# Layer 0 dense stage: one PSUM pair per node group takes its own-node term from VectorE instead of TensorE

A Trainium2 kernel in raw Bass, reviewed for correctness before it was run.

## The reference

~~~python
import numpy as np
import jax
import jax.numpy as jnp
def _softmax(x, axis=-1):
    return jax.nn.softmax(x, axis=axis)
def _gelu(x):
    return jax.nn.gelu(x, approximate=True)
def _silu(x):
    return jax.nn.silu(x)
def _sigmoid(x):
    return jax.nn.sigmoid(x)
def _layernorm(x, axis=-1, eps=1e-05):
    m = jnp.mean(x, axis=axis, keepdims=True)
    v = jnp.var(x, axis=axis, keepdims=True)
    return (x - m) / jnp.sqrt(v + eps)
def _scatter_add(tgt, idx, src, axis=0):
    return tgt.at[idx].add(src)
def _segment_sum(src, seg, n):
    return jax.ops.segment_sum(src, seg, n)
kernel_name = 'mk_gnn_resnorm_d2_gnn_r8_15daa0'
def setup_inputs(seed: int=0):
    np.random.seed(seed)
    _w = jnp.asarray
    def _rec_inputs():
        import jax
        import jax.numpy as jnp
        _gk = jax.random.key(seed)
        x = -0.0002117 + 1 * jax.random.normal(jax.random.fold_in(_gk, 1), (12500, 256), jnp.float32)
        src = jax.random.randint(jax.random.fold_in(_gk, 2), (200000,), 0, 12500, jnp.int32)
        dst = jax.random.randint(jax.random.fold_in(_gk, 3), (200000,), 0, 12500, jnp.int32)
        _o = jnp.argsort(dst, stable=True)
        src = src[_o]
        dst = dst[_o]
        edge_weight = jax.random.uniform(jax.random.fold_in(_gk, 12), (200000,), jnp.float32, 0.0, 0.999998)
        return (x, src, dst, edge_weight)
    x, src, dst, edge_weight = _rec_inputs()
    def _L0_gnn_setup():
        import jax, jax.numpy as jnp
        import numpy as np
        N, D_DIM, K, R = (12500, 256, 4, 16)
        E_RAND = 200000
        ETA, LAM, C = (0.5, 0.1, 0.5)
        key = jax.random.key(seed)
        k1, k2, k3, k4 = jax.random.split(key, 4)
        Z = jax.random.normal(k1, (N, D_DIM), jnp.float32)
        U = jax.random.normal(k2, (K, D_DIM, R), jnp.float32) / np.float32(np.sqrt(D_DIM))
        Dmat = jax.random.normal(k3, (D_DIM, D_DIM), jnp.float32) / np.float32(np.sqrt(D_DIM))
        head_w = jnp.ones((K,), jnp.float32) / K
        rnd = jax.random.randint(k4, (2, E_RAND), 0, N)
        loops = jnp.stack([jnp.arange(N), jnp.arange(N)])
        edge_index = jnp.concatenate([rnd, loops], axis=1)
        return {'Z': Z, 'U': U, 'Dmat': Dmat, 'head_w': head_w, 'edge_index': edge_index}
    _L0_gnn_all = _L0_gnn_setup()
    _L0_gnn_in = {k: v for k, v in _L0_gnn_all.items() if k in ('U', 'Dmat', 'head_w')}
    del _L0_gnn_all
    def _L1_gnn_setup():
        import jax, jax.numpy as jnp
        import numpy as np
        N = 12500
        E = 37500
        D = 256
        def _mean_aggregate(x, edge_index, num_nodes):
            src, dst = (edge_index[0], edge_index[1])
            msgs = x[src]
            summed = jax.ops.segment_sum(msgs, dst, num_segments=num_nodes)
            counts = jax.ops.segment_sum(jnp.ones((edge_index.shape[1],), x.dtype), dst, num_segments=num_nodes)
            return summed / jnp.maximum(counts, 1.0)[:, None]
        key = jax.random.key(seed)
        k1, k2, k3, k4, k5, k6 = jax.random.split(key, 6)
        x = jax.random.normal(k1, (N, D), dtype=jnp.float32)
        edge_index = jax.random.randint(k2, (2, E), 0, N, dtype=jnp.int64)
        edge_weight = jax.random.uniform(k3, (E,), dtype=jnp.float32)
        lim = 1.0 / np.sqrt(D)
        W_l = jax.random.uniform(k4, (D, D), dtype=jnp.float32, minval=-lim, maxval=lim)
        b_l = jax.random.uniform(k5, (D,), dtype=jnp.float32, minval=-lim, maxval=lim)
        W_r = jax.random.uniform(k6, (D, D), dtype=jnp.float32, minval=-lim, maxval=lim)
        return {'x': x, 'edge_index': edge_index, 'edge_weight': edge_weight, 'W_l': W_l, 'b_l': b_l, 'W_r': W_r}
    _L1_gnn_all = _L1_gnn_setup()
    _L1_gnn_in = {k: v for k, v in _L1_gnn_all.items() if k in ('W_l', 'b_l', 'W_r')}
    del _L1_gnn_all
    return {'x': x, 'src': src, 'dst': dst, 'edge_weight': edge_weight, 'L0_gnn_U': _L0_gnn_in['U'], 'L0_gnn_Dmat': _L0_gnn_in['Dmat'], 'L0_gnn_head_w': _L0_gnn_in['head_w'], 'L1_gnn_W_l': _L1_gnn_in['W_l'], 'L1_gnn_b_l': _L1_gnn_in['b_l'], 'L1_gnn_W_r': _L1_gnn_in['W_r']}
def reference(x, src, dst, edge_weight, L0_gnn_U, L0_gnn_Dmat, L0_gnn_head_w, L1_gnn_W_l, L1_gnn_b_l, L1_gnn_W_r):
    import jax
    import jax.numpy as jnp
    def _L0_gnn_ref(Z, U, Dmat, head_w, edge_index):
        import jax, jax.numpy as jnp
        import numpy as np
        N, D_DIM, K, R = (12500, 256, 4, 16)
        E_RAND = 200000
        ETA, LAM, C = (0.5, 0.1, 0.5)
        src, dst = (edge_index[0], edge_index[1])
        scale = np.float32(np.sqrt(R))
        ZU = jnp.einsum('nd,kdr->knr', Z, U)
        zs = ZU[:, src, :]
        zd = ZU[:, dst, :]
        logits = (zs * zd).sum(-1) / scale
        seg_max = jax.vmap(lambda l: jax.ops.segment_max(l, dst, num_segments=N))(logits)
        exp_l = jnp.exp(logits - seg_max[:, dst])
        seg_sum = jax.vmap(lambda e: jax.ops.segment_sum(e, dst, num_segments=N))(exp_l)
        alpha = exp_l / (seg_sum[:, dst] + 1e-16)
        weighted = alpha[..., None] * zs
        agg = jax.vmap(lambda w_: jax.ops.segment_sum(w_, dst, num_segments=N))(weighted)
        w = jax.nn.softmax(head_w)
        ssa = jnp.einsum('k,knr,kdr->nd', w, agg, U)
        Z_half = (1.0 - C) * Z + C * ssa
        DZ = Z_half @ Dmat.T
        residual = Z_half - DZ @ Dmat
        grad_step = Z_half + ETA * (residual @ Dmat)
        return jax.nn.relu(grad_step - ETA * LAM)
    def _L1_gnn_ref(x, edge_index, edge_weight, W_l, b_l, W_r):
        import jax, jax.numpy as jnp
        import numpy as np
        N = 12500
        E = 37500
        D = 256
        def _mean_aggregate(x, edge_index, num_nodes):
            src, dst = (edge_index[0], edge_index[1])
            msgs = x[src]
            summed = jax.ops.segment_sum(msgs, dst, num_segments=num_nodes)
            counts = jax.ops.segment_sum(jnp.ones((edge_index.shape[1],), x.dtype), dst, num_segments=num_nodes)
            return summed / jnp.maximum(counts, 1.0)[:, None]
        h = x
        agg = _mean_aggregate(x, edge_index, x.shape[0])
        out = agg @ W_l.T + b_l
        out = out + x @ W_r.T
        out = jax.nn.relu(out)
        return out + h
    edge_index = jnp.stack([src, dst])
    x = _layernorm(x + _L0_gnn_ref(x, L0_gnn_U, L0_gnn_Dmat, L0_gnn_head_w, edge_index), axis=-1)
    x = _layernorm(x + _L1_gnn_ref(x, edge_index, edge_weight, L1_gnn_W_l, L1_gnn_b_l, L1_gnn_W_r), axis=-1)
    return x
_drawn_inputs = setup_inputs
def setup_inputs(seed=0):
    import zlib
    import numpy as np
    out = dict(_drawn_inputs(seed))
    spreads = {'L0_gnn_head_w': (0.25, 0.6)}
    factors = {'L0_gnn_U': 3.195, 'L1_gnn_b_l': 4.6}
    for name, (base, spread) in spreads.items():
        noise = np.random.default_rng([zlib.crc32(name.encode()), seed]).standard_normal(out[name].shape)
        drawn = base * np.exp(spread * noise) if base else spread * noise
        out[name] = jnp.asarray(drawn.astype(out[name].dtype))
    for name, factor in factors.items():
        out[name] = (out[name] * factor).astype(out[name].dtype)
    return out
~~~

## The kernel before

This version passed the check below.

Parts that the change does not touch are left out, as marked.

~~~python
from contextlib import ExitStack
import concourse.bass as bass
from concourse import mybir
P = 128
ALU = mybir.AluOpType
ACT = mybir.ActivationFunctionType
AX_X = mybir.AxisListType.X
F32 = mybir.dt.float32
I32 = mybir.dt.int32
U32 = mybir.dt.uint32
ETA, LAM = 0.5, 0.1
STEP = ETA * LAM
MIX = 0.5
LOWEST = -1.0e38
OUT_OF_RANGE = float(1 << 20)
BF16 = mybir.dt.bfloat16
def wait(engine, semaphore, count):
    if not isinstance(count, int) or count > 0:
        engine.wait_ge(semaphore, count)
def rounds(engine, n, body):
    body(0)
    with engine.Fori(1, n) as i:
        body(i)
def gnn_kernel(nc, x, src, dst, U, Dmat, head_w, W_l, b_l, W_r, out):
    N, D = x.shape
    E, = src.shape
    H, _, R = U.shape
    F = H * R
    KD = D // P
    NB = -(-N // P)
    GB = 7
    NG = NB // GB
    GN = GB * P
    NQ = -(-GB // 2)
    PAIRS = [range(2 * q, min(2 * q + 2, GB)) for q in range(NQ)]
    NP = NB * P
    TAIL = N - (NB - 1) * P
    C = 34
    NCH = 46
    COLS = C * NCH
    EP = COLS * P
    ELAST = E - COLS * (P - 1)
    ROW = F + 2 * H
    FW = 64
    NF = E // FW
    FP = 125
    FQ = NF // FP
    S1 = 3
    CA = 24
    GC = 4
    NGC = -(-C // GC)
    LOOK = S1 * C
    NZ = 4
    assert FP * FQ == NF and FQ * FW <= C * F and CA % GC == 0 and NGC % 2 == 1 and C % GC == 2 and NG * GB == NB and NG % 2 == 0 and NCH % 2 == 0 and NG < NCH // S1 and 0 < ELAST <= COLS and NF * FW == E
    assert E <= EP and D == 2 * P
    zu_rows = nc.dram_tensor("zu_rows", (NP, F), F32, kind="Internal").ap()
    z_at_start = nc.dram_tensor("z_at_start", (EP + NP, F), F32, kind="Internal").ap()
    rows0 = nc.dram_tensor("rows0", (EP, ROW), F32, kind="Internal").ap()
    x1 = nc.dram_tensor("x1", (NP, D), F32, kind="Internal").ap()
    rows1 = nc.dram_tensor("rows1", (EP, D), F32, kind="Internal").ap()
    own = [nc.dram_tensor(f"own{k}", (NP, D), F32, kind="Internal").ap() for k in range(2)]
    with ExitStack() as ctx:
        def sb(name, shape, dt=F32):
            return ctx.enter_context(nc.sbuf_tensor("sb_" + name, shape, dt))
        def bank(name, n=1):
            return ctx.enter_context(nc.psum_tensor("ps_" + name, [P, n * 512], F32))
        def sem(name):
            return ctx.enter_context(nc.semaphore(name))
        def sems(name, n):
            return [sem(f"{name}{i}") for i in range(n)]
        big = sb("big", [P, S1 * C * D])
        slot1 = [big[:, s * C * D:(s + 1) * C * D].rearrange("p (c f) -> p c f", f=D) for s in range(S1)]
        at = [0]
        def in_big(words):
            at[0] += words
            assert at[0] <= S1 * C * D
            return big[:, at[0] - words:at[0]]
        regA = in_big(4 * C * F)
        dst_i = regA[:, 2 * C * F:2 * C * F + COLS + 2].bitcast(I32)
        zero = regA[:, C * F:2 * C * F]
        zs = [regA[:, s * C * F:(s + 1) * C * F].rearrange("p (c f) -> p c f", f=F) for s in range(2)]
        zd = [regA[:, (2 + s) * C * F:(3 + s) * C * F].rearrange("p (c f) -> p c f", f=F) for s in range(2)]
        zu = in_big(NB * F).rearrange("p (b f) -> p b f", f=F)
        fence = regA[0:FP, 3 * C * F:3 * C * F + FQ * FW].bitcast(I32).rearrange("p (c j) -> p c j", j=FW)
        hot_lo = in_big(FQ * P // 2)[0:FP, :].bitcast(BF16).rearrange("p (c j) -> p c j", j=P)
        hot_hi = in_big(FQ * NB // 2)[0:FP, :].bitcast(BF16).rearrange("p (c j) -> p c j", j=NB)
        rows0_words = in_big(2 * C * ROW)
        row0 = [rows0_words[:, s * C * ROW:(s + 1) * C * ROW].rearrange("p (c f) -> p c f", f=ROW) for s in range(2)]
        col_i = rows0_words[:, 0:COLS].bitcast(I32)
        same, ends = (rows0_words[:, k * COLS:(k + 1) * COLS] for k in (1, 2))
        Wraw = in_big(2 * KD * D).rearrange("p (w k n) -> p w k n", w=2, k=KD)
        Dm = in_big(KD * D).rearrange("p (k n) -> p k n", k=KD)
        DtD = in_big(KD * D).rearrange("p (k n) -> p k n", k=KD)
        yg = [big[:, s * GB * D:(s + 1) * GB * D].rearrange("p (b f) -> p b f", f=D) for s in range(2)]
        aggn = [big[:, 2 * GB * D + s * GB * F:2 * GB * D + (s + 1) * GB * F].rearrange("p (b f) -> p b f", f=F)
                for s in range(2)]
# ... lines 97 to 122 left out
        M = sb("M", [P, KD, D])
        G = sb("G", [F, D])
        WT = sb("WT", [P, 2, KD, D])
# ... lines 126 to 151 left out
        keepc = sb("keepc", [P, C])
        mx = [sb(f"mx{s}", [P, H, C + 1]) for s in range(2)]
        ex_sb = sb("ex_sb", [P, H, C])
        rec = sb("rec", [P, GB, H])
        stats = [sb(f"stats{s}", [P, GB, 6]) for s in range(2)]
        mv = [sb(f"mv{s}", [P, GB, 2]) for s in range(2)]
        rstd = [sb(f"rstd{s}", [P, GB]) for s in range(2)]
        shiftm = [sb(f"shiftm{s}", [P, GB]) for s in range(2)]
        got = scratch[:, 0:D]
        T0 = bank("T0")
        O0 = bank("O0")
        E0 = bank("E0")
        V0 = bank("V0", 5)
        T = [T0[:, :], E0[:, :]]
        O = [O0[:, :], V0[:, 0:512]]
        B = [V0[:, 512:1024], V0[:, 1024:1536]]
        Q = [V0[:, 1536:2048], V0[:, 2048:2560]]
        zd_full = V0[:, 0:C * F].rearrange("p (c f) -> p c f", f=F)
        at_small = C * F
        kp_ps = V0[:, at_small:at_small + C]
        kneg = V0[:, at_small + C:at_small + 2 * C]
        zcar = V0[:, at_small + 2 * C:at_small + 2 * C + F]
        zhead = V0[:, at_small + 2 * C + F:at_small + 2 * C + 2 * F]
        assert at_small + 2 * C + 2 * F <= 5 * 512
        ex = E0[:, 0:2 * H * C].rearrange("p (a h c) -> p a h c", a=2, h=H)
        def sums_at(j):
            at = (j // GC) % 2 * GC * D + j % GC * D if j < (NGC - 1) * GC else 2 * GC * D + j % GC * D
            return V0[:, at:at + D]
        car = E0[:, 0:D]
        T_of = [t.rearrange("p (j f) -> p j f", f=D) for t in T + Q]
        O_of = [t.rearrange("p (j f) -> p j f", f=D) for t in O + B]
        pads_set = sem("pads_set"); zero_set = sem("zero_set"); zero_filled = sems("zero_filled", NZ)
        fences_loaded = sem("fences_loaded"); edges_loaded = sem("edges_loaded"); edge_ends = sem("edge_ends")
        weights_loaded = sem("weights_loaded"); u_loaded = sem("u_loaded"); iotas_done = sem("iotas_done"); consts_done = sem("consts_done")
        xg_loaded = sems("xg_loaded", 2); xg_used = sems("xg_used", 2)
        xt_made = sem("xt_made"); xt_copied = sem("xt_copied"); zu_made = sem("zu_made"); zu_copied = sem("zu_copied")
        zu_stored = sem("zu_stored"); dve_step = sem("dve_step")
        hot_made = sem("hot_made"); hist_made = sem("hist_made"); hist_scanned = sem("hist_scanned")
        rows_counted = sem("rows_counted"); row_step = sem("row_step"); rows_known = sem("rows_known")
        found_rows = sems("found_rows", 2)
        first_known = sem("first_known"); next_made = sem("next_made"); nodes_known = sem("nodes_known"); z_scattered = sem("z_scattered")
        zcar_loaded = sem("zcar_loaded")
        w_pe = sem("w_pe"); w_dve = sem("w_dve"); w_exp = sem("w_exp")
        idx_ready = sems("idx_ready", 2); zs_gathered = sems("zs_gathered", 2)
        zd_loaded = sems("zd_loaded", 2); zd_used = sems("zd_used", 2)
        zd_filled = sem("zd_filled"); zcar_saved = sem("zcar_saved"); product_done = sem("product_done")
        kneg_done = sem("kneg_done"); kp_copied = sem("kp_copied"); mcar_done = sem("mcar_done"); max_done = sem("max_done")
        diff_done = sem("diff_done"); exp_done = sem("exp_done"); exp_sb_done = sem("exp_sb_done"); weights_read = sem("weights_read"); max_stored = sem("max_stored")
        restart_added = sem("restart_added"); weighted = sem("weighted")
        sums_done = sems("sums_done", 2); scar_saved = sem("scar_saved"); rows0_stored = sems("rows0_stored", 2)
        mend_pe = sem("mend_pe"); mend_dve = sem("mend_dve"); mend_act = sem("mend_act"); mend_dma = sem("mend_dma")
        zd_begun = sem("zd_begun"); head_made = sem("head_made"); sums_begun = sem("sums_begun")
        bg_loaded = sems("bg_loaded", 2); bg_turned = sems("bg_turned", 2); bg_copied = sems("bg_copied", 2)
        bg_made = sems("bg_made", 2); bg_out = sems("bg_out", 2); bg_done = sems("bg_done", 2)
        bg_stored = sems("bg_stored", 2)
        def slot_sems(name):
            return [sems(f"{name}{layer}_", 2) for layer in range(2)]
        n_gathered = slot_sems("n_gathered"); n_loaded = slot_sems("n_loaded"); n_stored = slot_sems("n_stored")
        agg_step = sem("agg_step"); n_idx = sems("n_idx", 2); n_scaled = sem("n_scaled"); n_turned = sems("n_turned", 2)
        n_copied = sems("n_copied", 2); n_made = sems("n_made", 2); n_taken = sems("n_taken", 2)
        n_summed = sems("n_summed", 2); n_stats = sems("n_stats", 2); n_mv = sems("n_mv", 2)
        n_std = sems("n_std", 2); n_inv = sems("n_inv", 2); n_rstd = sems("n_rstd", 2); n_normed = sems("n_normed", 2)
        idx1_ready = sems("idx1_ready", S1); r_gathered = [sems(f"r_gathered{k}_", S1) for k in range(2)]
        keepc_made = sem("keepc_made"); col_summed = sem("col_summed"); col_copied = sem("col_copied")
        r_stored = sems("r_stored", S1); car1_saved = sem("car1_saved")
        DA = 15
        NW = 5
        gate = sem("gate")
        block = ctx.enter_context(nc.Block())
        def edge_cols(dram, c):
            return dram.rearrange("(p c) f -> p c f", p=P)[:, bass.ds(c * C, C), :]
        def blocks(dram, g, first_block, n):
            return dram[bass.ds((g * GB + first_block) * P, n * P), :].rearrange("(b p) f -> p b f", p=P)
        def node_group(dram, g):
            return blocks(dram, g, 0, GB)
        @block.sync
        def _(sp):
            for a, b in ((0, 112), (112, FP)):
                sp.dma_start(fence[a:b], dst[a * FQ * FW:b * FQ * FW].rearrange("(p c j) -> p c j", c=FQ, j=FW)
                             ).then_inc(fences_loaded, 16)
            def load_weights():
                sp.dma_start(Dm[:, :, :], Dmat.rearrange("(k p) n -> p k n", p=P)).then_inc(weights_loaded, 16)
                sp.dma_start(Wraw[:, 0, :, :], W_l.rearrange("(k p) n -> p k n", p=P)).then_inc(weights_loaded, 16)
                sp.dma_start(Wraw[:, 1, :, :], W_r.rearrange("(k p) n -> p k n", p=P)).then_inc(weights_loaded, 16)
                sp.dma_start(bias[:, :], b_l.rearrange("(a n) -> a n", a=1)).then_inc(weights_loaded, 16)
                sp.dma_start(hw[:, 0, :], head_w.rearrange("(a n) -> a n", a=1).broadcast_to([F, H])
                           ).then_inc(weights_loaded, 16)
            EVEN = 112
            def load_edges():
                whole_d = dst[0:COLS * (P - 1)].rearrange("(p c) -> p c", c=COLS)
                whole_s = src[0:COLS * (P - 1)].rearrange("(p c) -> p c", c=COLS)
                sp.wait_ge(pads_set, 3)
                for a, b in ((0, EVEN), (EVEN, P - 1)):
                    sp.dma_start(dst_i[a:b, 1:COLS + 1], whole_d[a:b]).then_inc(edges_loaded, 16)
                    sp.dma_start(src_i[a:b, 0:COLS], whole_s[a:b]).then_inc(edges_loaded, 16)
                sp.dma_start(dst_i[P - 1:P, 1:ELAST + 1],
                             dst[COLS * (P - 1):E].rearrange("(p c) -> p c", p=1)).then_inc(edges_loaded, 16)
                sp.dma_start(src_i[P - 1:P, 0:ELAST],
                             src[COLS * (P - 1):E].rearrange("(p c) -> p c", p=1)).then_inc(edges_loaded, 16)
            def load_group(to, dram, g, done, rows=P):
                sp.dma_start(to[:, 0:GB - 1, :], blocks(dram, g, 0, GB - 1)).then_inc(done, 16)
                sp.dma_start(to[0:rows, GB - 1, :], dram[bass.ds((g * GB + GB - 1) * P, rows), :]
                             ).then_inc(done, 16)
            def load_x(i, s, rows=P):
                wait(sp, xg_used[s], i)
                load_group(xg[s], x, 2 * i + s, xg_loaded[s], rows)
            def store_zu(i, s):
                sp.wait_ge(zu_copied, 2 * i + s + 1)
                sp.dma_start(node_group(zu_rows, 2 * i + s), zu[:, bass.ds((2 * i + s) * GB, GB), :]
                             ).then_inc(zu_stored, 16)
            load_x(0, 0)
            load_x(0, 1)
            load_edges()
            with sp.Fori(1, NG // 2 - 1) as i:
                for s in range(2):
                    load_x(i, s)
                for s in range(2):
# ... lines 269 to 300 left out
            def node_in(layer, i, s, rows=P):
                g = 2 * i + s
                wait(sp, n_made[0] if layer == 0 else n_summed[1], NQ * (g - 1))
                sp.dma_start(yg[s], node_group(own[layer], g)).then_inc(n_loaded[layer][s], 16)
                if layer == 0:
                    wait(sp, n_summed[0], NQ * (g - 1))
# ... lines 307 to 342 left out
        def _(pool):
# ... lines 344 to 381 left out
            for q in range(NZ):
                pool.wait_ge(zero_filled[q], 16 * len(range(q, NCH, NZ)))
            for b in range(NB):
                pool.indirect_dma_start(z_at_start, bass.IndirectOffsetOnAxis(ap=scat_i[:, b:b + 1].bitcast(U32), axis=0),
# ... lines 386 to 400 left out
            def node_gathers(layer):
                def body(i):
                    for s in range(2):
                        g = 2 * i + s
                        pool.wait_ge(n_idx[layer], g + 1)
                        wait(pool, n_scaled if layer == 0 else n_turned[1], g - 1 if layer == 0 else NQ * (g - 1))
                        pool.sem_inc(gate, 1)
                        for b in range(GB):
# ... lines 409 to 434 left out
        def _(pe):
# ... lines 436 to 446 left out
            def project(i):
                if isinstance(i, int):
                    pe.wait_ge(u_loaded, 16 * H)
                for n in range(2 * NQ + 1):
# ... lines 451 to 455 left out
                    if n < 2 * NQ:
                        s, q = n // NQ, n % NQ
                        if q == 0:
                            pe.wait_ge(xg_loaded[s], 32 * (i + 1))
                        for j, b in enumerate(PAIRS[q]):
                            for k in range(KD):
                                mm = pe.transpose(T[n % 2][:, j * D + k * P:j * D + (k + 1) * P],
                                                  xg[s][:, b, k * P:(k + 1) * P], ident[:, :])
                        mm.then_inc(xt_made, 1)
                    if n > 0:
# ... lines 466 to 468 left out
                        pe.wait_ge(xt_copied, 2 * NQ * i + m + 1)
                        for j, b in enumerate(PAIRS[q]):
                            for k in range(KD):
                                mm = pe.matmul(B[s][:, b * F:(b + 1) * F],
# ... lines 473 to 480 left out
            for m in range(KD):
                for k in range(KD):
                    if m == 0 and k == 0:
                        pe.wait_ge(weights_loaded, 16 * NW)
                    mm = pe.matmul(O[0][:, m * D:(m + 1) * D], Dm[:, k, m * P:(m + 1) * P], Dm[:, k, :],
# ... lines 486 to 504 left out
            mm.then_inc(w_pe, 1)
            def background(layer):
                right_of = M if layer == 0 else WT[:, 1]
                def body(g):
                    pe.wait_ge(bg_loaded[layer], 32 * (g + 1))
                    for b in range(GB + 1):
                        if b < GB:
                            wait(pe, bg_copied[layer], GB * g + b)
                            for k in range(KD):
                                mm = pe.transpose(T[0][:, k * P:(k + 1) * P], xg[0][:, b, k * P:(k + 1) * P],
                                                  ident[:, :])
                            mm.then_inc(bg_turned[layer], 1)
                        if b > 0:
                            m = b - 1
                            o = O[0][:, 0:D]
                            wait(pe, bg_out[layer], GB * g + m)
                            if layer == 1:
                                pe.matmul(o, ones_row[:, :], bias[:, :], start=True, stop=False)
                            pe.wait_ge(bg_copied[layer], GB * g + m + 1)
                            for k in range(KD):
                                mm = pe.matmul(o, tileT[m % 2][:, k * P:(k + 1) * P], right_of[:, k, :],
                                               start=(layer == 0 and k == 0), stop=(k == KD - 1))
                            mm.then_inc(bg_made[layer], 1)
                rounds(pe, NG, body)
            pe.wait_ge(w_dve, 9 + 2 * KD)
            background(0)
            pe.wait_ge(mend_dve, 5)
            for k in range(4):
                mm = pe.transpose(T[0][0:F, k * P:(k + 1) * P], scratch[:, 512 + k * F:512 + (k + 1) * F], ident[:, :])
            mm.then_inc(mend_pe, 1)
            pe.wait_ge(mend_dve, 10)
            for k in range(3):
                mm = pe.transpose(T[1][:, k * F:(k + 1) * F], scratch[0:F, 1024 + k * (P + 1):1024 + k * (P + 1) + P],
                                  ident[0:F, 0:F])
            mm.then_inc(mend_pe, 1)
            def dense(layer):
                parts = 1 if layer == 0 else KD
                width = F if layer == 0 else P
                def body(i):
                    for s in range(2):
                        g = 2 * i + s
                        pe.wait_ge(n_scaled if layer == 0 else n_gathered[1][s],
                                   g + 1 if layer == 0 else 16 * GB * (i + 1))
                        for q in range(NQ):
                            wait(pe, n_copied[layer], NQ * (g - 1) + q + 1)
                            pe.sem_inc(gate, 1)
                            of = aggn[s] if layer == 0 else ng1[s]
                            for j, b in enumerate(PAIRS[q]):
                                for k in range(parts):
                                    mm = pe.transpose(T_of[q][0:width, j, k * P:(k + 1) * P],
                                                      of[:, b, k * width:(k + 1) * width], ident[:, :])
                            mm.then_inc(n_turned[layer], 1)
                        for q in range(NQ):
                            wait(pe, n_taken[layer], NQ * (g - 1) + q + 1)
                            if layer == 0 and q == 0:
                                pe.wait_ge(n_loaded[layer][s], 48 * (i + 1))
                            pe.wait_ge(n_copied[layer], NQ * g + q + 1)
                            for j, b in enumerate(PAIRS[q]):
                                if layer == 0:
                                    pe.matmul(O_of[q][:, j, :], ident[:, :], yg[s][:, b, :], start=True, stop=False)
                                for k in range(parts):
                                    mm = pe.matmul(O_of[q][:, j, :], turned[q][0:width, j, k * P:(k + 1) * P],
                                                   G[:, :] if layer == 0 else WT[:, 0, k, :],
                                                   start=(layer == 1 and k == 0), stop=(k == parts - 1))
                            mm.then_inc(n_made[layer], 1)
                rounds(pe, NG // 2, body)
            dense(0)
            background(1)
            pe.wait_ge(mend_dve, DA + 4)
            for k in range(KD):
                mm = pe.transpose(T[0][:, k * P:(k + 1) * P], scratch[:, 512 + k * P:512 + (k + 1) * P], ident[:, :])
            mm = pe.transpose(T[0][:, KD * P:(KD + 1) * P], scratch[:, 512 + KD * P:512 + (KD + 1) * P], ident[:, :])
            mm.then_inc(mend_pe, 1)
            pe.wait_ge(mend_dve, DA + 8)
            for k in range(KD):
                mm = pe.transpose(T[1][:, k * P:(k + 1) * P], scratch[:, 1024 + k * (P + 1):1024 + k * (P + 1) + P],
                                  ident[:, :])
            mm.then_inc(mend_pe, 1)
            dense(1)
        @block.scalar
        def _(act):
            for h in range(H):
                act.dma_start(Uc[:, :, h * R:(h + 1) * R], U[h].rearrange("(k p) r -> p k r", p=P)
                              ).then_inc(u_loaded, 16)
            z_flat = z_at_start[0:EP, :].rearrange("(p a) f -> p (a f)", p=P)
            def fill(k, q):
                wait(act, zero_filled[q], 16 * k)
                act.dma_start(z_flat[:, bass.ds((NZ * k + q) * C * F, C * F)], zero).then_inc(zero_filled[q], 16)
            act.wait_ge(zero_set, 1)
            def project(i):
                for s in range(2):
                    for q in range(NQ):
                        if q % 2 == 0:
                            fill(i, 2 * s + q // 2)
                        n, width = s * NQ + q, len(PAIRS[q]) * D
                        act.wait_ge(xt_made, 2 * NQ * i + n + 1)
                        act.copy(tileT[n % 2][:, 0:width], T[n % 2][:, 0:width]).then_inc(xt_copied, 1)
                    act.sem_inc(xg_used[s], 1)
                    act.wait_ge(zu_made, 2 * i + s + 1)
                    act.copy(zu[:, bass.ds((2 * i + s) * GB, GB), :],
                             B[s][:, 0:GB * F].rearrange("p (b f) -> p b f", f=F)).then_inc(zu_copied, 1)
            rounds(act, NG // 2, project)
            act.wait_ge(edges_loaded, 16 * 6)
            for s in range(2):
                act.copy(idx[s][:, :], src_i[:, s * C:(s + 1) * C]).then_inc(idx_ready[s], 1)
            for k in range(NG // 2, -(-NCH // NZ)):
                for q in range(min(NZ, NCH - NZ * k)):
                    fill(k, q)
            act.wait_ge(w_dve, 8)
            act.activation(hw[:, 1, :], hw[:, 0, :], ACT.Exp, bias=hws[:, 0:1]).then_inc(w_exp, 1)
            def background_step(layer, g, b):
                if b < GB:
                    act.wait_ge(bg_turned[layer], GB * g + b + 1)
                    act.copy(tileT[b % 2][:, 0:KD * P], T[0][:, 0:KD * P]).then_inc(bg_copied[layer], 1)
                if b == 0:
                    wait(act, bg_stored[layer], 16 * g)
                else:
                    act.wait_ge(bg_made[layer], GB * g + b)
                    to, o = hg[0][:, b - 1, :], O[0][:, 0:D]
                    ins = act.activation(to, o, ACT.Identity, bias=neg_step[:, 0:1]) if layer == 0 else act.copy(to, o)
                    ins.then_inc(bg_out[layer], 1)
                if b == GB:
# ... lines 627 to 631 left out
            def weights_of_edges(i, with_background):
                for s in range(2):
# ... lines 634 to 647 left out
                    act.copy(idx[s][:, :], src_i[:, bass.ds((2 * i + s + 2) * C, C)]).then_inc(idx_ready[s], 1)
                    if with_background and s == 0:
                        background(0, i)
            weights_of_edges(0, True)
# ... lines 652 to 662 left out
            def node_groups(layer):
# ... lines 664 to 683 left out
                def body(i):
                    for s in range(2):
                        g = 2 * i + s
                        there = not isinstance(i, int) or i > 0
                        if there:
                            std(i - 1, s)
                        for q in range(NQ):
                            act.wait_ge(n_turned[layer], NQ * g + q + 1)
                            wait(act, n_made[layer], NQ * (g - 1) + q + 1)
                            n = len(PAIRS[q])
                            act.copy(turned[q][0:part, 0:n, 0:width], T_of[q][0:part, 0:n, 0:width]
                                     ).then_inc(n_copied[layer], 1)
                            if there and q > 0:
                                for b in PAIRS[q - 1]:
                                    norm(i - 1, s, b)
                        if there:
# ... lines 700 to 702 left out
                for s in range(2):
                    std(NG // 2 - 1, s)
                    for b in range(GB):
                        norm(NG // 2 - 1, s, b)
                    store(NG // 2 - 1, s, rows=P if layer == 0 or s == 0 else TAIL)
            node_groups(0)
            def keep_sums(i, s, with_background):
                c = S1 * i + s
                for g in range(NGC):
# ... lines 712 to 718 left out
                    act.copy(slot1[s][:, cols, :],
                             V0[:, first_word:first_word + width].rearrange("p (c f) -> p c f", f=D)
                             ).then_inc(col_copied, 1)
                    if with_background and g <= GB:
                        background_step(1, i, g)
            rounds(act, NG, lambda i: [keep_sums(i, s, s == 0) for s in range(S1)])
# ... lines 725 to 728 left out
        def _(dve):
# ... lines 730 to 949 left out
            mend(dve.tensor_copy(wideR[:, 1, :].rearrange("p (h r) -> p h r", r=R), over_heads(got[:, F + H:ROW])))
            mend(dve.tensor_tensor(wideR[:, 2, :], cr[:, 2, :], wideR[:, 1, :], ALU.max))
            dve.tensor_tensor(scratch[:, 512:512 + F], cr[:, 2, :], wideR[:, 2, :], ALU.subtract)
            mend(dve.tensor_tensor(scratch[:, 512 + F:512 + 2 * F], wideR[:, 1, :], wideR[:, 2, :], ALU.subtract))
            dve.wait_ge(mend_act, 2)
            ea = scratch[:, 512:512 + F]
            eb = scratch[:, 512 + F:512 + 2 * F]
            part1 = scratch[:, 512 + 6 * F:512 + 7 * F]
            part2 = scratch[:, 512 + 7 * F:512 + 8 * F]
            dve.tensor_tensor(part1, cr[:, 0, :], ea, ALU.mult)
            dve.tensor_tensor(part2, cr[:, 1, :], ea, ALU.mult)
            dve.tensor_tensor(got[:, 0:F], got[:, 0:F], eb, ALU.mult)
            done(dve.tensor_tensor(wideR[:, 0, :], wideR[:, 0, :], eb, ALU.mult))
            heads = [w.rearrange("p (h r) -> p h r", r=R)[:, :, 0] for w in (part2, wideR[:, 0, :], wideR[:, 2, :])]
            mend(dve.tensor_tensor(got[:, 0:F], got[:, 0:F], part1, ALU.add))
            dve.tensor_tensor(got[:, F:F + H], heads[0], heads[1], ALU.add)
            mend(dve.tensor_copy(got[:, F + H:ROW], heads[2]))
            assert m[0] == DA, m[0]
            def first_indices(layer):
                for s in range(2):
                    dve.tensor_copy(nidx[s][:, :], last_i[:, s * GB:(s + 1) * GB]).then_inc(n_idx[layer], 1)
            def next_indices(layer, i, s):
                dve.wait_ge(n_gathered[layer][s], 16 * GB * (i + 1))
                dve.tensor_copy(nidx[s][:, :], last_i[:, bass.ds((2 * i + s + 2) * GB, GB)]
                                ).then_inc(n_idx[layer], 1)
            def scale(i, s):
                g = 2 * i + s
                next_indices(0, i, s)
                wait(dve, n_scaled, g)
                dve.tensor_scalar(rec[:, :, :], ng0[s][:, :, F:F + H], 1e-16, None, ALU.add).then_inc(agg_step, 1)
                dve.wait_ge(agg_step, 3 * g + 1)
                dve.reciprocal(rec[:, :, :], rec[:, :, :]).then_inc(agg_step, 1)
                dve.wait_ge(agg_step, 3 * g + 2)
                dve.tensor_tensor(rec[:, :, :], rec[:, :, :],
                                  filled[:, bass.ds(g * GB, GB)].unsqueeze(2).broadcast_to([P, GB, H]), ALU.mult
                                  ).then_inc(agg_step, 1)
                dve.wait_ge(agg_step, 3 * g + 3)
                wait(dve, n_turned[0], NQ * (g - 1))
                dve.tensor_tensor(aggn[s].rearrange("p b (h r) -> p b h r", r=R),
                                  ng0[s][:, :, 0:F].rearrange("p b (h r) -> p b h r", r=R),
                                  rec[:, :, :].unsqueeze(3).broadcast_to([P, GB, H, R]), ALU.mult
                                  ).then_inc(n_scaled, 1)
            def finish_stats(layer, i, s):
                dve.wait_ge(n_std[layer], 2 * i + s + 1)
                dve.reciprocal(rstd[s][:, :], rstd[s][:, :]).then_inc(n_inv[layer], 1)
                dve.wait_ge(n_inv[layer], 2 * i + s + 1)
                dve.scalar_tensor_tensor(out=shiftm[s][:, :], in0=mv[s][:, :, 0], scalar=-1.0, in1=rstd[s][:, :],
                                         op0=ALU.mult, op1=ALU.mult).then_inc(n_rstd[layer], 1)
            def combine(layer, i, s):
                g = 2 * i + s
                before = (i, 0) if s else (i - 1, 1)
                there = not (isinstance(i, int) and i == 0 and s == 0)
                dve.wait_ge(n_loaded[layer][s], 48 * (i + 1))
                wait(dve, n_normed[layer], g - 1)
                for q in range(NQ + 1):
                    if q < NQ:
                        dve.wait_ge(n_made[layer], NQ * g + q + 1)
                        pair = slice(2 * q, 2 * q + len(PAIRS[q]))
                        if layer == 0:
                            dve.tensor_tensor(hg[s][:, pair, :], O_of[q][:, 0:len(PAIRS[q]), :],
                                              xg[s][:, pair, :], ALU.max).then_inc(n_taken[0], 1)
                        else:
                            for j, b in enumerate(PAIRS[q]):
                                ins = dve.scalar_tensor_tensor(out=yg[s][:, b, :], in0=O_of[q][:, j, :],
                                                               scalar=inv[:, bass.ds(g * GB + b, 1)],
                                                               in1=yg[s][:, b, :], op0=ALU.mult, op1=ALU.add)
                            ins.then_inc(n_taken[1], 1)
                            dve.wait_ge(n_taken[1], NQ * g + q + 1)
                            dve.scalar_tensor_tensor(out=hg[s][:, pair, :], in0=xg[s][:, pair, :], scalar=2.0,
                                                     in1=yg[s][:, pair, :], op0=ALU.mult, op1=ALU.max
                                                     ).then_inc(n_summed[1], 1)
                    if q == 1 and there:
                        finish_stats(layer, *before)
                    if q > 0:
                        dve.wait_ge(n_taken[0] if layer == 0 else n_summed[1], NQ * g + q)
                        for b in PAIRS[q - 1]:
                            dve.bn_stats(stats[s][:, b, :], hg[s][:, b, :]).then_inc(n_stats[layer], 1)
                dve.wait_ge(n_stats[layer], GB * (g + 1))
                if layer == 0:
                    dve.sem_inc(n_summed[0], NQ)
                else:
                    dve.sem_inc(gate, 1)
                for b in range(GB):
                    dve.bn_aggr(mv[s][:, b, :], stats[s][:, b, :]).then_inc(n_mv[layer], 1)
            first_indices(0)
            scale(0, 0)
            scale(0, 1)
            combine(0, 0, 0)
            with dve.Fori(1, NG // 2) as i:
                scale(i, 0)
                combine(0, i - 1, 1)
                scale(i, 1)
                combine(0, i, 0)
            combine(0, NG // 2 - 1, 1)
            finish_stats(0, NG // 2 - 1, 1)
            dve.memset(car, 0.0).then_inc(car1_saved, 1)
            for s in range(S1):
                dve.tensor_copy(idx[s][:, :], src_i[:, s * C:(s + 1) * C]).then_inc(idx1_ready[s], 1)
            def sum_rows(i, s):
                c = S1 * i + s
                wait(dve, col_summed, c * C)
                dve.tensor_copy(keepc[:, :], keep[:, bass.ds(c * C, C)]).then_inc(keepc_made, 1)
                dve.wait_ge(keepc_made, c + 1)
                for j in range(C):
                    if j == 0:
                        dve.wait_ge(r_gathered[0][s], 16 * CA * (i + 1))
                        dve.wait_ge(car1_saved, c + 1)
                    elif j == CA:
                        dve.wait_ge(r_gathered[1][s], 16 * (C - CA) * (i + 1))
                    if j % GC == 0:
                        g = j // GC
                        held = (c - 1) * NGC + NGC - 2 + g if g < 2 else c * NGC + g - 1 if g < NGC - 1 else c * NGC
                        wait(dve, col_copied, held)
                    if j > 0:
                        dve.wait_ge(col_summed, c * C + j)
                    before = car if j == 0 else sums_at(j - 1)
                    dve.scalar_tensor_tensor(out=sums_at(j), in0=before, scalar=keepc[:, j:j + 1],
# ... lines 1067 to 1106 left out
_INS = ['x', 'src', 'dst', 'L0_gnn_U', 'L0_gnn_Dmat', 'L0_gnn_head_w', 'L1_gnn_W_l', 'L1_gnn_b_l', 'L1_gnn_W_r']
def kernel(**inputs):
# ... lines 1109 to 1115 left out
    for name in _INS:
        a = _np.ascontiguousarray(inputs[name])
        arrays[f"in_{name}_dram"] = a
        args.append(nc.dram_tensor(f"in_{name}_dram", a.shape, _mybir.dt.from_np(a.dtype), kind="ExternalInput").ap())
    args.append(nc.dram_tensor("out_dram", inputs["x"].shape, _mybir.dt.float32, kind="ExternalOutput").ap())
# ... lines 1121 to 1124 left out
~~~

## The change

The change moves part of the layer 0 dense work from TensorE to VectorE. For the pair `q == BY_DVE` of each node group, TensorE skips the identity matmul that brings `yg` into the accumulation and starts the group with the `G` matmul. VectorE then adds `yg` to the PSUM pair in place, signals `own_added`, and takes the maximum with `xg` as before. The other three pairs, and all of layer 1, keep their form.

~~~diff
--- before.py
+++ after.py
@@ -32,8 +32,9 @@
     NG = NB // GB
     GN = GB * P
     NQ = -(-GB // 2)
     PAIRS = [range(2 * q, min(2 * q + 2, GB)) for q in range(NQ)]
+    BY_DVE = 1
     NP = NB * P
     TAIL = N - (NB - 1) * P
     C = 34
     NCH = 46
@@ -206,9 +207,9 @@
         bg_stored = sems("bg_stored", 2)
         def slot_sems(name):
             return [sems(f"{name}{layer}_", 2) for layer in range(2)]
         n_gathered = slot_sems("n_gathered"); n_loaded = slot_sems("n_loaded"); n_stored = slot_sems("n_stored")
-        agg_step = sem("agg_step"); n_idx = sems("n_idx", 2); n_scaled = sem("n_scaled"); n_turned = sems("n_turned", 2)
+        agg_step = sem("agg_step"); own_added = sem("own_added"); n_idx = sems("n_idx", 2); n_scaled = sem("n_scaled"); n_turned = sems("n_turned", 2)
         n_copied = sems("n_copied", 2); n_made = sems("n_made", 2); n_taken = sems("n_taken", 2)
         n_summed = sems("n_summed", 2); n_stats = sems("n_stats", 2); n_mv = sems("n_mv", 2)
         n_std = sems("n_std", 2); n_inv = sems("n_inv", 2); n_rstd = sems("n_rstd", 2); n_normed = sems("n_normed", 2)
         idx1_ready = sems("idx1_ready", S1); r_gathered = [sems(f"r_gathered{k}_", S1) for k in range(2)]
@@ -559,14 +560,14 @@
                             if layer == 0 and q == 0:
                                 pe.wait_ge(n_loaded[layer][s], 48 * (i + 1))
                             pe.wait_ge(n_copied[layer], NQ * g + q + 1)
                             for j, b in enumerate(PAIRS[q]):
-                                if layer == 0:
+                                if layer == 0 and q != BY_DVE:
                                     pe.matmul(O_of[q][:, j, :], ident[:, :], yg[s][:, b, :], start=True, stop=False)
                                 for k in range(parts):
                                     mm = pe.matmul(O_of[q][:, j, :], turned[q][0:width, j, k * P:(k + 1) * P],
                                                    G[:, :] if layer == 0 else WT[:, 0, k, :],
-                                                   start=(layer == 1 and k == 0), stop=(k == parts - 1))
+                                                   start=((layer == 1 or q == BY_DVE) and k == 0), stop=(k == parts - 1))
                             mm.then_inc(n_made[layer], 1)
                 rounds(pe, NG // 2, body)
             dense(0)
             background(1)
@@ -1004,8 +1005,12 @@
                 for q in range(NQ + 1):
                     if q < NQ:
                         dve.wait_ge(n_made[layer], NQ * g + q + 1)
                         pair = slice(2 * q, 2 * q + len(PAIRS[q]))
+                        if layer == 0 and q == BY_DVE:
+                            o = O_of[q][:, 0:len(PAIRS[q]), :]
+                            dve.tensor_tensor(o, o, yg[s][:, pair, :], ALU.add).then_inc(own_added, 1)
+                            dve.wait_ge(own_added, g + 1)
                         if layer == 0:
                             dve.tensor_tensor(hg[s][:, pair, :], O_of[q][:, 0:len(PAIRS[q]), :],
                                               xg[s][:, pair, :], ALU.max).then_inc(n_taken[0], 1)
                         else:
~~~

## The check

The check is the build for the chip, then a run in the instruction-level simulator with its race detector on. The run must end, and the outputs must be finite and agree with the reference within bounds. The ways it can end:

A. it passes
B. a data race: two accesses to the same memory (SBUF, PSUM or DRAM) that nothing orders, a PSUM bank conflict among them
C. a semaphore race: a wait that different increments can meet, or an increment or clear that is not ordered with a wait and can change what the wait sees
D. deadlock or hang: instructions wait on each other for ever, whether the build finds the cycle, the simulator stops, or the run times out
E. NaN or inf turns up in an output or on the way
F. wrong values: finite, but they differ from the reference by more than the check allows
G. a read of memory that was never written or still holds another tile's data, or an access out of bounds
H. the build refuses the kernel: no space, an operand or instruction that the hardware rules do not allow, or a check of the builder such as low-precision accumulation
I. the chip stops the program with an error

## The review, before the run

**Buffer `yg[s]`, which gains a reader.** In layer 0 only TensorE read it before, through `pe.matmul(O_of[q][:, j, :], ident[:, :], yg[s][:, b, :], ...)`. Now VectorE also reads blocks 2 and 3 in `dve.tensor_tensor(o, o, yg[s][:, pair, :], ALU.add)`. The writer is the sync queue in `node_in`:

- `wait(sp, n_made[0] if layer == 0 else n_summed[1], NQ * (g - 1))`
- `sp.dma_start(yg[s], node_group(own[layer], g))`
- only afterwards `wait(sp, n_summed[0], NQ * (g - 1))`, which precedes the `xg` load.

For layer 0 the reload therefore waits only on `n_made[0]`, which TensorE raises. That count covered every reader before the change. It does not cover the VectorE add.

With numbers: NB = 98, NG = 14, NQ = 4. The load for g = 2 goes into `yg[0]`, which holds group 0, and waits for `n_made[0] >= 4`. The preceding `node_in` for g = 1 has `n_summed[0]` target 0, so it holds nothing back.

For group 0, TensorE needs `n_scaled >= 1`, the first load and the ScalarE copies. Its `n_taken` targets are not positive at g = 0. VectorE runs `scale(0, 0)`, `scale(0, 1)`, then `combine(0, 0, 0)`. The second `scale` waits in `next_indices` for all seven gathers of group 1. TensorE can reach `n_made[0] = 4` during that wait, and the DMA then overwrites `yg[0]` before VectorE adds it.

In steady state the load for g has `n_made[0] >= 4*(g-1)` and, from the previous `node_in`, `n_summed[0] >= 4*(g-2)`. The second count covers groups up to g-3. TensorE's last `n_taken` wait for group g-2 is `n_taken[0] >= 4*(g-2)`, which also covers only groups up to g-3. The `q == 1` add of group g-2 is ordered with none of these. The hazard exists for the twelve loads g = 2 to 13. A wait on `own_added >= g-1`, or the existing `n_summed[0]` wait placed before the `yg` load, would order them.

Layer 1 is different: its reload waits on `n_summed[1]`, which VectorE raises after its last `yg` read.

**PSUM pair `O_of[1]`.** This is the first bank of `V0`. VectorE waits `n_made >= 4g+2` before the add. TensorE's next write to it waits `n_taken >= 4g+2`, and that increment sits on the `max` after the add. No bank conflict appears.

**Accumulation flags.** For `q == 1` each half starts with `start=True`, and parts = 1, so each is a single complete matmul. The second start clears the bank's written bits but not the first half's data, and nothing accumulates there later. The other pairs keep the identity matmul as their start.

**Same-engine dependence.** The `max` reads what the add wrote, and `dve.wait_ge(own_added, g + 1)` separates them. There is one increment per layer 0 group, in group order, so the count is exact and ends at 14.

**Operand rules.** The add has one PSUM input, one SBUF input and an fp32 PSUM output. The Trainium skill's PSUM page allows at most one PSUM tensor input to VectorE and requires 4-byte writes there, so both rules hold. Shapes agree: two blocks of 256 columns.

**First load.** VectorE waits `n_loaded[layer][s] >= 48*(i+1)` at the top of `combine`, so the initial `yg` data has arrived.

**Deadlock.** The added wait follows its own increment on the same engine, so no cycle is formed.

**Numerics.** An fp32 add replaces an identity product; the sum is the same apart from rounding. If the reload wins, blocks 2 and 3 of a group receive the own-node term of the group two later. That value is finite and wrong, but the race detector should speak first.

**Least trusted place:** the `n_made[0]` wait in `node_in`, whose count no longer stands for all readers of `yg[s]`.

Chances: A 3%, B 91%, C 1%, D 1%, E 0.5%, F 2%, G 0.5%, H 0.5%, I 0.5%.

Forecast: B

## The result

The version failed with a data race.

~~~text
RaceCondition: Single-core race (core 0)
WRITE(sb_big) without proper synchronization with prior op READ(sb_big) which is DVE instruction #7039, but this WRITE is only synchronized with DVE instructions through #7032. The current op is SDMA packets on HWDGE queue of SP (qSPDynamicHW) engines 0,1,2,3,4,5,6,7,8,9,10,11,12,13,14,15 (#149 on engine 0).
Prior Instruction I-5617 : DVE TensorTensor wait:S[n_made0]>=2 out=[dt.float32@ps_V0_set:[[2560, 128], [1, 512]]] in=[dt.float32@ps_V0_set:[[2560, 128], [1, 512]], dt.float32@sb_big_set+512:[[26112, 128], [1, 512]]] op=AluOpType.add  update:S[own_added]++1
Current Instruction I-311 :  SP DMACopy out=[dt.float32@sb_big_set:[[26112, 128], [256, 7], [1, 256]], R64[SP_bcreg0_lo:SP_bcreg0_hi]] in=[dt.float32@own0_set:R[SP_tmp_309][[256, 128], [32768, 7], [1, 256]], R64[SP_bcreg0_lo:SP_bcreg0_hi]] queue=qSPDynamicHW mode=Copy oob_is_err=True cce_op=AluOpType.bypass single_packet=False ant_dge_precooked=True  update:S[n_loaded0_0]+=16
~~~

## The repair

A later version passed the same check. Against the failing version:

~~~diff
--- before.py
+++ after.py
@@ -295,19 +295,19 @@
             load_zd(NG - 1)
             bg_store(0, NG - 2)
             bg_load(0, NG - 1, rows=TAIL)
             load_zd(NG)
             bg_store(0, NG - 1)
             with sp.Fori(NG + 1, NCH // 2) as i:
                 load_zd(i)
             def node_in(layer, i, s, rows=P):
                 g = 2 * i + s
-                wait(sp, n_made[0] if layer == 0 else n_summed[1], NQ * (g - 1))
+                wait(sp, n_taken[0] if layer == 0 else n_summed[1], NQ * (g - 1))
                 sp.dma_start(yg[s], node_group(own[layer], g)).then_inc(n_loaded[layer][s], 16)
                 if layer == 0:
                     wait(sp, n_summed[0], NQ * (g - 1))
                 load_group(xg[s], x if layer == 0 else x1, g, n_loaded[layer][s], rows)
             def node_phase(layer):
                 sp.wait_ge(bg_stored[layer], 16 * NG)
                 for s in range(2):
                     node_in(layer, 0, s)
                 with sp.Fori(1, NG // 2 - 1) as i:
~~~

## Why

The change gives `yg[s]` a second reader in layer 0 but leaves the reload of `yg[s]` waiting for the first reader only. The new read is `dve.tensor_tensor(o, o, yg[s][:, pair, :], ALU.add).then_inc(own_added, 1)`. The reload is guarded by `wait(sp, n_made[0] if layer == 0 else n_summed[1], NQ * (g - 1))`. TensorE raises `n_made[0]` after its matmuls. Before the change TensorE was the only layer 0 reader of `yg`, so the count was enough.

The tool's message names these two accesses. The prior read has input `sb_big_set+512` with 512 words per partition. With D = 256 these are blocks 2 and 3 of `yg[0]`, the pair `q == 1`. Its wait, `n_made0>=2`, is `NQ * g + q + 1` with NQ = 4, g = 0 and q = 1, so it is the add of group 0.

The write covers `[256, 7], [1, 256]` from the start of `sb_big`, which is all of `yg[0]`, and raises `n_loaded0_0`. Its source address comes from a register, so it lies in the `Fori` loop rather than the peeled calls. The first such load of slot 0 is g = 2, which waits for `n_made[0]` to reach 4. The message does not print the trip.

Nothing behind that count reaches the add:

- For group 0, TensorE waits `n_scaled >= 1`, then the first load and the ScalarE copies. Its `n_taken` and reuse `n_copied` targets are zero or negative.
- VectorE issues `scale(0, 0)`, `scale(0, 1)` and only then `combine(0, 0, 0)`. TensorE can therefore reach 4 while VectorE is still in `scale(0, 1)`.

The instruction numbers fit. If bare waits take no number, then counting back from #7039, the add, gives one `max` for pair 0 and five instructions of `scale(0, 1)`. The next one back is #7032, the last instruction of `scale(0, 0)`, which raises `n_scaled` to 1. The message says the write is ordered with VectorE only "through #7032".

By the same arithmetic, on the lines printed, all twelve loads g = 2 to 13 are exposed. The previous `node_in` leaves `n_summed[0] >= 4*(g-2)`, which covers groups up to g-3, and the read at risk is in group g-2. The tool reported only one case.

The repair is the single line that replaces `n_made[0]` with `n_taken[0]` in that wait. Each layer 0 `max` raises `n_taken[0]` once, four per group. For pair 1 the `max` comes after `dve.wait_ge(own_added, g + 1)`, so the add has finished. A count of `NQ * (g - 1)` therefore means that every add through group g-2 is done.

TensorE's reads stay covered too. Each `max` waits first for its own `n_made` count, and the last of group g-2 waits for `4*(g-1)`, the old target. This is a real cure: the load now waits for both readers. It adds no cycle, because `combine` of group g-2 does not need load g. The later version passed the check.

The add is the prior instruction of the message, but the fault is in its read of `yg[0]`: its write to PSUM, the altered `start` flag and the `own_added` wait are not at fault, and the repair leaves them alone. The evidence does not settle how often the DMA would win, or what outputs the failing version would give if it ran on.

## On a chip

Yes, harm is possible on a chip: if the DMA lands before VectorE reads blocks 2 and 3, the group gets the own-node term of the group two later, and nothing in the printed code would notice. This rests on the code, where no semaphore orders the two, and on the Trainium skill's overview page, "Trainium Architecture — The Big Picture", which says engines run in parallel and unsynchronised access to the same memory is a real hazard. How often the timing would go wrong was not run.

## The review in hindsight

The review named the right buffer, wait line and letter. The deciding step was to list the readers of `yg[s]` again after the change and compare them with what the reload waits for: "That count covered every reader before the change. It does not cover the VectorE add."

It then tried to rescue the code through indirect orderings and closed each with numbers. The g = 1 call leaves no wait, TensorE's group 0 has no positive `n_taken` target, and in steady state both counts stop at group g-3. It also used VectorE's issue order, `scale(0, 1)` before `combine(0, 0, 0)`, to show that TensorE can finish group 0 first. The pair of instruction numbers in the message fits that order.

Its proposed remedies differ from the applied one. Placing the existing `n_summed[0]` wait first would also order the two, but later than needed. A wait on `own_added` would order them as well, but the `n_made[0]` wait would have to stay beside it, since alone it says nothing of TensorE's later pairs. Neither was run. No real flaw was found.

## What to carry to other kernels

When work that reads a buffer moves from one engine to another, find every wait that guards the next write of that buffer and check whether its semaphore is raised after the new reader. A count raised by the old engine can keep its exact value and no longer mean that the buffer is free. For a replacement, look at a semaphore raised when the last reader completes, and check reader by reader whether the waits before it cover the others. Check the peeled first trips with real numbers, because targets of zero or less remove the indirect orderings that later trips may have.
